# A change to a kernel

A Trainium2 kernel in raw Bass. Each change is traced through the code before it is run; then its result is given, and at the end why.

## The inputs

From the reference program:

~~~python
kernel_name = 'mk_prb_d1_jaxref_r8_58ccf2'
_drawn_inputs = setup_inputs
def setup_inputs(seed: int=0):
    np.random.seed(seed)
    _w = jnp.asarray
    def _L0_attn_setup():
        import jax, jax.numpy as jnp
        import numpy as np
        B, S, D = (2, 256, 256)
        N_HEADS, N_KV_HEADS = (16, 4)
        HEAD_DIM = D // N_HEADS
        def _apply_rope(xh, positions):
            Dh = xh.shape[-1]
            half = Dh // 2
            freqs = 1.0 / 10000.0 ** (jnp.arange(half, dtype=jnp.float32) / half)
            angles = positions[:, None].astype(jnp.float32) * freqs[None, :]
            cos, sin = (jnp.cos(angles), jnp.sin(angles))
            xp = xh.reshape(*xh.shape[:-1], half, 2)
            x0, x1 = (xp[..., 0], xp[..., 1])
            r0 = x0 * cos - x1 * sin
            r1 = x0 * sin + x1 * cos
            return jnp.stack([r0, r1], axis=-1).reshape(xh.shape)
        key = jax.random.key(seed)
        ks = jax.random.split(key, 5)
        x = jax.random.normal(ks[0], (B, S, D), dtype=jnp.float32)
        W_q = jax.random.normal(ks[1], (D, D), dtype=jnp.float32) * 0.02
        W_k = jax.random.normal(ks[2], (D, N_KV_HEADS * HEAD_DIM), dtype=jnp.float32) * 0.02
        W_v = jax.random.normal(ks[3], (D, N_KV_HEADS * HEAD_DIM), dtype=jnp.float32) * 0.02
        W_o = jax.random.normal(ks[4], (D, D), dtype=jnp.float32) * 0.02
        return {'x': x, 'W_q': W_q, 'W_k': W_k, 'W_v': W_v, 'W_o': W_o}
    _L0_attn_in = _L0_attn_setup()
    def _L0_ffn_setup():
        import jax, jax.numpy as jnp
        import numpy as np
        NUM_EXPERTS = 8
        TOP_K = 2
        HIDDEN = 256
        INTER = 256
        SWIGLU_LIMIT = 7.0
        BATCH, SEQ = (4, 256)
        key = jax.random.key(seed)
        k0, k1, k2, k3, k4 = jax.random.split(key, 5)
        x = jax.random.normal(k0, (BATCH, SEQ, HIDDEN), jnp.float32)
        Wr = jax.random.normal(k1, (HIDDEN, NUM_EXPERTS), jnp.float32) * 0.02
        Wg = jax.random.normal(k2, (NUM_EXPERTS, HIDDEN, INTER), jnp.float32) * 0.02
        Wu = jax.random.normal(k3, (NUM_EXPERTS, HIDDEN, INTER), jnp.float32) * 0.02
        Wd = jax.random.normal(k4, (NUM_EXPERTS, INTER, HIDDEN), jnp.float32) * 0.02
        return {'hidden_states': x, 'Wr': Wr, 'Wg': Wg, 'Wu': Wu, 'Wd': Wd}
    _L0_ffn_in = _L0_ffn_setup()
    _d = {'L0_attn_x': _L0_attn_in['x'], 'L0_attn_W_q': _L0_attn_in['W_q'], 'L0_attn_W_k': _L0_attn_in['W_k'], 'L0_attn_W_v': _L0_attn_in['W_v'], 'L0_attn_W_o': _L0_attn_in['W_o'], 'L0_ffn_Wr': _L0_ffn_in['Wr'], 'L0_ffn_Wg': _L0_ffn_in['Wg'], 'L0_ffn_Wu': _L0_ffn_in['Wu'], 'L0_ffn_Wd': _L0_ffn_in['Wd']}
    _x0 = _d['L0_attn_x']
    _d['L0_attn_x'] = jax.random.normal(jax.random.fold_in(jax.random.key(seed), 1), (2, 1024, 256), dtype=_x0.dtype)
    del _x0
    return _d
def setup_inputs(seed=0):
    import zlib
    import numpy as np
    out = dict(_drawn_inputs(seed))
    spreads = {}
    factors = {'L0_attn_W_q': 8.0,
     'L0_attn_W_k': 8.0,
     'L0_attn_W_v': 8.0,
     'L0_attn_W_o': 8.0,
     'L0_ffn_Wr': 5.458,
     'L0_ffn_Wg': 4.736,
     'L0_ffn_Wu': 4.683,
     'L0_ffn_Wd': 4.686}
    for name, (base, spread) in spreads.items():
        noise = np.random.default_rng([zlib.crc32(name.encode()), seed]).standard_normal(out[name].shape)
        drawn = base * np.exp(spread * noise) if base else spread * noise
        out[name] = jnp.asarray(drawn.astype(out[name].dtype))
    for name, factor in factors.items():
        out[name] = (out[name] * factor).astype(out[name].dtype)
    return out
~~~

## The kernel

This version passes the check below. Parts that the changes do not touch are left out, as marked.

~~~python
import math
from contextlib import ExitStack
import numpy as np
import concourse.bass as bass
from concourse import mybir
F32 = mybir.dt.float32
F32R = mybir.dt.float32r
BF16 = mybir.dt.bfloat16
I32 = mybir.dt.int32
U32 = mybir.dt.uint32
ALU = mybir.AluOpType
ACT = mybir.ActivationFunctionType
X_AXIS = mybir.AxisListType.X
P = 128
HD = 16
# ... lines 16 to 18 left out
def build(nc, x, w_q, w_k, w_v, w_o, w_r, w_g, w_u, w_d, cos_t, sin_t, out):
    B, S, D = x.shape
    C = D // P
    NH = w_q.shape[1] // HD
    KV = w_k.shape[1] // HD
    R = NH // KV
    E, _, F = w_g.shape
    NT = B * S // P
    ST_T = S // P
    G = B * KV
    HALF = S // 2
# ... lines 30 to 32 left out
    STACK = 4 * HD
    QUART = HALF // 2
    KCOLS = HALF + QUART
    SLOTS = 2 * NT + E - 1
    STEPS = R // 2 * QT
    TURN = 4
    NI = 4 * STEPS + 1
    NTAKEN = 3 * STEPS + 1
    NV = KV * HD + E
    assert C == 2 and R == 4 and KT == 8 and QT == 4 and E == 8 and HALF == 512 and F == 256
    assert B == 2 and TB * P == HALF
# ... lines 44 to 50 stand in the diff
        def sb(name, shape, dt=F32):
            return ctx.enter_context(nc.sbuf_tensor(name, shape, dt))
        def sem(name):
            return ctx.enter_context(nc.semaphore(name))
        big = sb("big", [P, E * C * 3 * F])
        wgu = big[:, 0:E * C * 2 * F].rearrange("p (e c n) -> p e c n", e=E, c=C)
        wdn = big[:, E * C * 2 * F:].rearrange("p (e c n) -> p e c n", e=E, c=C)
        KC = KV // 2
        attn_t = big[:, 0:KC * B * S].rearrange("p (c t) -> p c t", c=KC)
        probs = [big[:, KC * B * S + i * R * HALF:KC * B * S + (i + 1) * R * HALF]
# ... lines 61 to 63 left out
        xn_t = [sb(f"xn_t{k}", [P, C, HALF]) for k in range(2 * B)]
        wqk = sb("wqk", [P, C, (NH + KV) * HD])
        wvr = sb("wvr", [P, C, KV * HD + E])
        wo_s = sb("wo_s", [P, KV // 2, D])
        cos_s = sb("cos_s", [P, S])
        sin_s = sb("sin_s", [P, S])
        rope_a = [sb(f"rope_a{m}", [P, KCOLS]) for m in range(3)]
        rope_b = [sb(f"rope_b{m}", [P, HALF]) for m in range(3)]
# ... lines 72 to 77 stand in the diff
        rstd = [sb(f"rstd{h}", [P, TB]) for h in range(2)]
        neg_shift = [sb(f"neg_shift{h}", [P, TB]) for h in range(2)]
        eps = sb("eps", [P, 1])
        v_all = sb("v_all", [P, NT, KV * HD])
        ident = sb("ident", [P, P])
# ... lines 83 to 99 left out
        slot_no = sb("slot_no", [P, SLOTS, E])
        slot_ge = sb("slot_ge", [P, SLOTS, E])
        slot_e = sb("slot_e", [P, SLOTS])
        slot_ei = sb("slot_ei", [P, SLOTS], I32)
# ... lines 104 to 111 left out
        token_of = sb("token_of", [P, SLOTS], U32)
        token_part = sb("token_part", [P, SLOTS])
# ... lines 114 to 126 left out
        ka = [sb(f"ka{p}", [P, 2, HALF], F32R) for p in range(2)]
        kb = [sb(f"kb{p}", [P, 2, HALF], F32R) for p in range(2)]
# ... lines 129 to 136 left out
        gain = [xn_t[0][:, i, :] for i in range(2)]
        larger = xn_t[1][:, 0, :]
        in_row = spare.bitcast(BF16)[:, 0:2 * NT * P].rearrange("p (n w) -> p n w", w=P)
        in_tile = rope_low[:, :, :].rearrange("p m q -> p (m q)").bitcast(BF16)[:, 0:2 * NT * 2 * SLOTS].rearrange(
            "p (n s w) -> p n s w", s=2, w=SLOTS)
        hot_tile = spare.bitcast(BF16)[:, 2 * NT * P:2 * NT * (P + SLOTS)].rearrange("p (n w) -> p n w", w=SLOTS)
# ... lines 143 to 149 left out
        pj_ps = [[half_bank(i) for i in ((4, 5, 6) if k % 2 else (0, 1, 3))] for k in range(2 * B)]
        inverse_ps = half_bank(2)[:, 0:2 * SLOTS]
# ... lines 152 to 157 left out
        last_y_ps = gu_ps[SLOTS % 2][:, 0:D]
# ... lines 159 to 162 left out
        def side(o, s):
            return o.rearrange("p (n d) -> p n d", d=32)[:, :, HD * s:HD * (s + 1)]
# ... lines 165 to 170 left out
        stacks_padded = sem("stacks_padded")
# ... lines 172 to 180 left out
        pj_ready = sem("pj_ready")
        pj_copied = sem("pj_copied")
# ... lines 183 to 188 left out
        qk_stored = [sem(f"qk_stored{m}") for m in range(3)]
# ... lines 190 to 216 left out
        ka_loaded = [sem(f"ka_loaded{p}") for p in range(2)]
        kb_loaded = [sem(f"kb_loaded{p}") for p in range(2)]
        v_staged = sem("v_staged")
        mx_scored = sem("mx_scored")
        mx_taken = sem("mx_taken")
# ... lines 222 to 232 left out
        y_gathered = sem("y_gathered")
        mix = sem("mix")
        wo_ready = sem("wo_ready")
        fin_ready = sem("fin_ready")
        stored = [sem(f"stored{i}") for i in range(4)]
# ... lines 238 to 258 stand in the diff
                return []
            return list(range(4 * STEPS * n // SHARED, 4 * STEPS * (n + 1) // SHARED))
        def out_tiles(n):
            return (range(0, KT), range(KT, KT + QT), range(KT + QT, NT))[n]
        def first_use(k):
            return 4 * k + (k > 0)
        def scored(v, i):
            return NI * v + i + (1 if isinstance(v, int) and v == 0 and i < TURN else 0)
        def taken(v, n):
            return NTAKEN * v + n - 1 + (1 if isinstance(v, int) and v == 0 and n < TURN else 0)
# ... lines 269 to 276 left out
        def _(sp):
            for k in range(2 * B):
                sp.dma_start(xs[:, k * TB:(k + 1) * TB, :], xt[:, k * TB:(k + 1) * TB, :]).then_inc(x_loaded[k], 16)
            wo_rows = w_o.rearrange("(r c s d) n -> r s d c n", r=R, s=2, d=HD)
            with sp.Fori(0, E) as e:
                for c in range(C):
                    sp.dma_start(wgu[:, e, c, 0:F], w_g[e, c * P:(c + 1) * P, :]).then_inc(experts_loaded, 16)
                    sp.dma_start(wgu[:, e, c, F:2 * F], w_u[e, c * P:(c + 1) * P, :]).then_inc(experts_loaded, 16)
                    sp.dma_start(wdn[:, e, c, :], w_d[e, c * P:(c + 1) * P, :]).then_inc(experts_loaded, 16)
            for r in range(R):
                for s in range(2):
                    sp.dma_start(wo_s[32 * r + HD * s:32 * r + HD * (s + 1), :, :], wo_rows[r, s]).then_inc(wo_loaded, 16)
            def store_part(q):
                k, m = PARTS[q]
                n, done = q % 3, qk_stored[q % 3]
                b, cols = k // 2, slice(k % 2 * HALF, (k % 2 + 1) * HALF)
                sp.wait_ge(lo_ready, q + 1)
                if m < 2:
                    q_rows = q_hl[b, 8 * m:8 * m + 8, :, cols].rearrange("n (s d) q -> s n d q", s=2)
# ... lines 296 to 313 stand in the diff
                for s in heads:
                    for j in range(2):
# ... lines 316 to 353 stand in the diff
                if not last:
                    sp.wait_ge(mx_scored, NI * (2 * g + 2) - 1)
                    load_ka(g + 2, p)
                for h in range(2):
                    u = 2 * g + h
                    sp.wait_ge(mx_taken, taken(u + 2, TURN))
                    load_m(1 - h)
                    if not last:
                        sp.wait_ge(st_ready, 2 * KT * (u + 1))
                        load_q(g + 2, h, 2 * p + h)
            with sp.Fori(0, G // 2 - 1) as j:
# ... lines 365 to 367 left out
            sp.wait_ge(mx_taken, taken(2 * G, 1))
            load_m(1)
            for t in range(NT):
                sp.wait_ge(fin_ready, t + 1)
                sp.dma_start(out_t[:, t, :], fin[t % 4]).then_inc(stored[t % 4], 16)
            for i in range(4):
                sp.wait_ge(stored[i], 16 * NT // 4)
        @block.gpsimd
        def _(pool):
# ... lines 377 to 389 left out
            pool.iota(slot_no[:, :, :], pattern=[[1, SLOTS], [0, E]], base=0, channel_multiplier=0,
# ... lines 391 to 397 left out
            for p in range(2):
                pool.memset(v_st[p][:, :, HD + 1:], 0.0).then_inc(pool_made, 1)
                pool.memset(v_st[p][:, :, HD:HD + 1], 1.0).then_inc(pool_made, 1)
            pool.wait_ge(pool_made, 16)
            for m in ms:
                pool.memset(m[:, :, :].bitcast(F32), 0.0).then_inc(stacks_padded, 1)
            pool.memset(ones_r[:, :].bitcast(F32), 1.0).then_inc(stacks_padded, 1)
            for m in mx:
                pool.memset(m[:, 0:STEPS, 1:2], -FAR).then_inc(stacks_padded, 1)
# ... lines 407 to 411 left out
            def times_cos(q):
                (k, m), n, rows_q = PARTS[q], q % 3, part_rows(q)
                if not vector_cos(q):
                    pool.wait_ge(pj_copied, 3 * k + m + 1)
# ... lines 416 to 420 left out
            def times_sin(q):
                (k, m), n, rows_q = PARTS[q], q % 3, part_rows(q)
# ... lines 423 to 429 left out
            pool.tensor_tensor(in_tile[:, :, 0, :], hot_tile, tile_first[:, :].unsqueeze(2).to_broadcast([P, 2 * NT, SLOTS]),
                               ALU.mult).then_inc(in_tile_ready, 1)
            times_cos(2)
            pool.wait_ge(xn_stored, 16 * 2 * B)
            pool.wait_ge(tokens_ready, 1)
            for t in range(4):
                gather_rows(t)
                if t < AHEAD:
                    times_sin(t)
# ... lines 439 to 446 stand in the diff
            def stage_v(g, p):
                pool.tensor_copy(v_st[p][:, :, 0:HD],
                                 v_all[:, (g // KV) * ST_T:(g // KV + 1) * ST_T, (g % KV) * HD:(g % KV + 1) * HD]).then_inc(v_staged, 1)
            pool.wait_ge(vr_taken, 4 * B)
# ... lines 451 to 453 left out
            for i in range(4):
                pool.wait_ge(y_stored[i], 16 * len(range(i, SLOTS, 4)))
# ... lines 456 to 471 left out
            for u in range(2 * G - 1):
# ... lines 473 to 476 left out
                pool.tensor_tensor(side(o_n[h], g % 2), side(o_q, 0),
                                   rden[:, :].unsqueeze(2).to_broadcast([P, HALF // 32, HD]), ALU.mult).then_inc(divided, 1)
# ... lines 479 to 481 left out
                if g % 2 and g < G - 1:
                    pool.wait_ge(attn_ready, g + h)
                    q0 = g // KV * S + h * HALF
                    pool.tensor_copy(attn_t[:, g % KV // 2, q0:q0 + HALF], o_t[h]).then_inc(o_t_free, 1)
# ... lines 486 to 489 left out
        def _(act):
            def by_chunk(w):
                return w.rearrange("(c p) n -> p c n", p=P)
            act.dma_start(wvr[:, :, 0:KV * HD], by_chunk(w_v)).then_inc(small_loaded, 16)
            act.dma_start(wvr[:, :, KV * HD:], by_chunk(w_r)).then_inc(small_loaded, 16)
            act.dma_start(wqk[:, :, 0:NH * HD], by_chunk(w_q)).then_inc(small_loaded, 16)
            act.dma_start(wqk[:, :, NH * HD:], by_chunk(w_k)).then_inc(small_loaded, 16)
            act.dma_start(cos_s[:, :], cos_t).then_inc(small_loaded, 16)
            act.dma_start(sin_s[:, :], sin_t).then_inc(small_loaded, 16)
            def copy_columns(k):
                for c in range(C):
                    act.wait_ge(tr_ready, C * k + c + 1)
                    act.activation(xn_t[k][:, c, :], tr_ps[c], ACT.Copy).then_inc(xn_t_ready, 1)
# ... lines 503 to 506 left out
            for k in range(2 * B):
# ... lines 508 to 511 left out
                    last = act.activation(xn[:, k * TB + j, :], xs[:, k * TB + j, :], ACT.Identity,
                                          bias=neg_shift[k % 2][:, j:j + 1], scale=rstd[k % 2][:, j:j + 1])
                last.then_inc(xn_ready, 1)
                if k:
                    copy_columns(k - 1)
# ... lines 517 to 527 stand in the diff
                n, rows_q = q % 3, part_rows(q)
                act.wait_ge(rope_done, q + 1)
                if q >= 3:
                    act.wait_ge(qk_stored[n], stored_before(q))
                act.activation(rope_hi[n][0:rows_q, 0:part_cols(q)], rope_a[n][0:rows_q, 0:part_cols(q)],
                               ACT.Copy).then_inc(hi_ready, 1)
# ... lines 534 to 541 left out
            def expert(t, i, first=False, last=False, beside=()):
                first_gains(beside[0:1])
                act.wait_ge(gu_ready, t + 1)
                act.activation(act_g[i], gu_ps[i][:, 0:F], ACT.Silu).then_inc(silu_ready, 1)
                if not last:
                    act.wait_ge(xt_ready, t + 2)
                    act.activation(rows_t[1 - i].rearrange("p c n -> p (c n)"), xt_ps[1 - i],
                                   ACT.Copy).then_inc(rows_t_ready, 1)
                if not first:
                    act.wait_ge(ht_ready, t)
                    act.activation(act_t[1 - i].rearrange("p c n -> p (c n)"), ht_ps[1 - i],
                                   ACT.Copy).then_inc(act_t_ready, 1)
                first_gains(beside[1:])
            act.wait_ge(xt_ready, 1)
            act.activation(rows_t[0].rearrange("p c n -> p (c n)"), xt_ps[0],
# ... lines 557 to 568 stand in the diff
            def exps(u, first=False, ahead=True):
                for kt in range(KT):
                    s = KT * u + kt
                    if not first or kt >= 2:
                        act.wait_ge(products_done, s - 1)
                    for j in range(2):
                        act.wait_ge(st_ready, 2 * s + j + 1)
                        act.activation(probs[kt % 2][:, 2 * j:2 * j + 2, :].rearrange("p r q -> p (r q)"),
                                       st_ps[j][:, :], ACT.Exp, scale=1.0 / math.sqrt(HD)).then_inc(exp_done, 1)
# ... lines 578 to 585 left out
        def _(dve):
            dve.sem_inc(o_free, 1)
            for b in range(B):
# ... lines 589 to 612 left out
            for b in range(B):
                for h in range(2):
# ... lines 615 to 617 left out
                    vr = vr_ps[k][:, 0:TB * (KV * HD + E)].rearrange("p (t n) -> p t n", t=TB)
                    nc.vector.tensor_copy(v_all[:, t0:t0 + TB, :], vr[:, :, 0:KV * HD]).then_inc(vr_taken, 1)
                    nc.vector.tensor_copy(logits[:, t0:t0 + TB, :], vr[:, :, KV * HD:]).then_inc(vr_taken, 1)
# ... lines 621 to 626 left out
            dve.wait_ge(vr_taken, 4 * B)
            numbers = expert_no[:, 0:NT, :]
            def pick(lg, k):
                link(nc.vector.tensor_reduce(top[:, k, :], lg[:, :, :], X_AXIS, ALU.max))
                link(nc.vector.tensor_tensor(cand[:, :, :], lg[:, :, :],
                                             top[:, k, :].unsqueeze(2).to_broadcast([P, NT, E]), ALU.is_ge))
# ... lines 633 to 635 left out
                link(nc.vector.tensor_tensor(onehot[:, k, :, :], cand[:, :, :],
                                             choice[:, k, :].unsqueeze(2).to_broadcast([P, NT, E]), ALU.is_equal))
# ... lines 638 to 646 left out
            src, step = 0, 1
            while step < 2 * NT:
                a, z = sums[src], sums[1 - src]
                nc.vector.tensor_copy(z[:, 0:step, :], a[:, 0:step, :])
                link(nc.vector.tensor_tensor(z[:, step:, :], a[:, step:, :], a[:, 0:2 * NT - step, :], ALU.add))
                src, step = 1 - src, 2 * step
            incl = sums[src]
            link(nc.vector.tensor_tensor(over[:, :, :], incl[:, 2 * NT - 1, :].unsqueeze(2).to_broadcast([P, E, NT]),
# ... lines 655 to 668 left out
            link(nc.vector.tensor_tensor(totals[:, :, :], totals[:, :, :],
                                         n_tiles[:, :].unsqueeze(1).to_broadcast([P, 2 * NT, E]), ALU.add))
# ... lines 671 to 678 left out
            dve.wait_ge(xn_stored, 16 * 2 * B)
            dve.wait_ge(tr_ready, C * 2 * B)
            nc.vector.tensor_tensor(hot_tile, place_tile[:, :].unsqueeze(2).to_broadcast([P, 2 * NT, SLOTS]),
                                    slot_no[:, :, 0].unsqueeze(1).to_broadcast([P, 2 * NT, SLOTS]),
                                    ALU.is_equal).then_inc(hot_tile_ready, 1)
            for i in range(4):
                n = slice(8 * i, 8 * (i + 1))
                nc.vector.tensor_tensor(in_row[:, n, :],
                                        place_row[:, n].unsqueeze(2).to_broadcast([P, 8, P]),
                                        row_no[:, :].unsqueeze(1).to_broadcast([P, 8, P]), ALU.is_equal).then_inc(in_row_ready, 1)
            def rope_sum(q):
                if 1 <= q <= NP:
                    n, rows_q = (q - 1) % 3, part_rows(q - 1)
                    dve.wait_ge(cos_done, q)
                    dve.wait_ge(sin_done, q)
                    added = nc.vector.tensor_tensor(rope_a[n][0:rows_q, 0:HALF], rope_a[n][0:rows_q, 0:HALF],
                                                    rope_b[n][0:rows_q, :], ALU.add)
                    if PARTS[q - 1][1] < 2:
                        added.then_inc(rope_done, 1)
                    else:
                        added.then_inc(k_summed, 1)
                        dve.wait_ge(k_summed, sum(PARTS[o][1] == 2 for o in range(q)))
                        nc.vector.tensor_tensor(rope_a[n][0:rows_q, HALF:KCOLS], rope_a[n][0:rows_q, 0:QUART],
                                                rope_a[n][0:rows_q, QUART:HALF], ALU.subtract).then_inc(rope_done, 1)
            def rope_step(q):
                if 2 <= q <= NP + 1:
                    n, rows_q = (q - 2) % 3, part_rows(q - 2)
                    dve.wait_ge(hi_ready, q - 1)
                    dve.wait_ge(rope_done, q - 1)
                    if q >= 5:
                        dve.wait_ge(qk_stored[n], stored_before(q - 2))
                    cols_q = part_cols(q - 2)
                    nc.vector.tensor_tensor(rope_lo[n][0:rows_q, 0:cols_q], rope_a[n][0:rows_q, 0:cols_q],
# ... lines 712 to 721 stand in the diff
                                             [d ^ 1 for d in range(32)]).then_inc(swapped, 1)
                    if vector_cos(q):
                        dve.wait_ge(hi_ready, q - 2)
                        dve.wait_ge(lo_ready, q - 2)
                        nc.vector.tensor_tensor(rope_a[n][0:rows_q, 0:HALF], projected(k, m)[0:rows_q, :],
                                                cos_s[0:rows_q, k % 2 * HALF:(k % 2 + 1) * HALF], ALU.mult).then_inc(cos_done, 1)
            rope_step(0)
            link(nc.vector.tensor_tensor(slot_ge[:, :, :], ends[:, :].unsqueeze(1).to_broadcast([P, SLOTS, E]),
# ... lines 730 to 733 left out
            link(nc.vector.tensor_copy(token_part[:, :], inverse_ps[:, 0:SLOTS]))
            nc.vector.tensor_tensor(token_of[:, :], inverse_ps[:, SLOTS:], token_part[:, :], ALU.add).then_inc(tokens_ready, 1)
# ... lines 736 to 739 left out
            for q in range(1, AHEAD):
                rope_sum(q)
                rope_step(q)
            def take_a(v, h, k):
                i = first_use(k) + 1
                dve.wait_ge(mx_scored, scored(v, i))
                nc.vector.reduce_max(mx[h][:, STEPS + k, 0:1], mx_ps[i % 3], axis=X_AXIS).then_inc(mx_taken, 1)
            def take_b(v, h, k):
                i = first_use(k) + 2
                dve.wait_ge(mx_scored, scored(v, i))
                nc.vector.reduce_max(mx[h][:, STEPS + k, 1:2], mx_ps[i % 3], axis=X_AXIS).then_inc(mx_taken, 1)
                dve.wait_ge(mx_scored, scored(v, i + 1))
                dve.wait_ge(gain_ready, STEPS * v + k + 1)
                nc.vector.tensor_tensor_reduce(larger, mx_ps[(i + 1) % 3], gain[k % 2], scale=1.0, scalar=-FAR,
                                               op0=ALU.add, op1=ALU.max,
                                               accum_out=mx[h][:, k, 0:1]).then_inc(mx_taken, 1)
            def join_maxima(v, h):
                dve.wait_ge(mx_taken, taken(v, NTAKEN))
                nc.vector.tensor_reduce(neg_mx[:, :], mx[h][:, :, :], X_AXIS, ALU.max, negate=True).then_inc(neg_mx_ready, 1)
            def split_maxima(v, h, i, sent):
                dve.wait_ge(mx_scored, i)
                if sent is not None:
                    dve.wait_ge(m_loaded[h], sent)
                turned = mx_ps[TURN % 3][0:R * QT, 0:P]
                nc.vector.tensor_copy(m_hi[h][:, :], turned).then_inc(m_hi_ready, 1)
                dve.wait_ge(m_hi_ready, v + 1)
                nc.vector.tensor_tensor(m_lo[h][:, :], turned, m_hi[h][:, :].bitcast(F32), ALU.subtract).then_inc(mx_taken, 1)
            def first_max(n):
# ... lines 768 to 770 left out
                else:
                    take_b(v, v, k)
                    if v and k == 0:
                        split_maxima(0, 0, scored(1, TURN), None)
                    if k == STEPS - 1:
                        join_maxima(v, v)
            def expert(t, i):
                dve.wait_ge(silu_ready, t + 1)
                nc.vector.tensor_scalar(act_g[i], act_g[i], CLAMP, -CLAMP, ALU.min, ALU.max).then_inc(clip_done, 1)
                dve.wait_ge(clip_done, t + 1)
                nc.vector.tensor_tensor(act_h[i], gu_ps[i][:, F:2 * F], act_g[i], ALU.mult).then_inc(act_ready, 1)
            def take_y(t, q, i, stores, y=None):
                dve.wait_ge(y_ready, t + 1)
# ... lines 784 to 803 stand in the diff
                dve.wait_ge(products_done, KT * (u + 1))
                if not first:
                    dve.wait_ge(divided, u)
                nc.vector.transpose(o_q, o_ps).then_inc(o_free, 1)
            def invert_sums(u):
                dve.wait_ge(o_free, u + 2)
                nc.vector.reciprocal(rden[:, :], o_q.rearrange("p (n d) -> p n d", d=32)[:, :, HD]).then_inc(rden_ready, 1)
# ... lines 811 to 814 left out
            def group(g, p, first=False):
                for h in range(2):
                    u = 2 * g + h
                    begun = first and h == 0
                    for k in range(STEPS):
# ... lines 820 to 827 left out
                        if k == 0:
                            split_maxima(u + 1, 1 - h, scored(u + 2, TURN), None if begun else 64 * (g + h))
                    turn_output(u, first and h == 0)
            for g in range(G - 1):
                group(g, g % 2, first=g == 0)
# ... lines 833 to 847 left out
            nc.vector.transpose(attn_t[:, KC - 1, (B - 1) * S:(B - 1) * S + HALF], o_n[0]).then_inc(attn_ready, 1)
# ... lines 849 to 852 left out
            nc.vector.tensor_tensor(side(o_n[1], 1), side(o_q, 0),
                                    rden[:, :].unsqueeze(2).to_broadcast([P, HALF // 32, HD]), ALU.mult).then_inc(divided, 1)
            dve.wait_ge(divided, u + 2)
            nc.vector.transpose(attn_t[:, KC - 1, (B - 1) * S + HALF:B * S], o_n[1]).then_inc(attn_ready, 1)
            finish(2)
        @block.tensor
        def _(pe):
# ... lines 860 to 872 left out
            for k in range(2 * B):
                if k < 2 * B - 1:
                    columns(k + 1)
                pe.wait_ge(xn_t_ready, C * (k + 1))
                for j in range(TB):
                    for c in range(C):
                        last = mm(vr_ps[k][:, j * NV:(j + 1) * NV], xn_t[k][:, c, j * P:(j + 1) * P], wvr[:, c, :],
                                  start=(c == 0), stop=(c == C - 1))
                last.then_inc(vr_ready, 1)
            def queries_keys(k, parts=(0, 1, 2)):
                for m in parts:
                    rows_m = (P, P, KV * HD)[m]
                    if k >= 2:
                        pe.wait_ge(pj_copied, 3 * (k - 2) + m + 1)
                    for c in range(C):
                        last = mm(pj_ps[k][m][0:rows_m, :], wqk[:, c, m * P:m * P + rows_m], xn_t[k][:, c, :],
                                  start=(c == 0), stop=(c == C - 1))
                    last.then_inc(pj_ready, 1)
            pe.wait_ge(vr_taken, 4 * B)
# ... lines 892 to 896 left out
            for k in range(1, 2 * B - 1):
                queries_keys(k)
            queries_keys(2 * B - 1, [0])
# ... lines 900 to 906 left out
            queries_keys(2 * B - 1, [1, 2])
            def score_first(v, q, p, k, ready=None):
                i, j, rows = first_use(k), k // QT, slice(k % QT * P, (k % QT + 1) * P)
                if ready is not None:
                    pe.wait_ge(mx_taken, ready)
                low, high = mx_ps[i % 3], mx_ps[(i + 1) % 3]
                mm(low.rearrange("p (c n) -> p c n", c=2), qs[q][0:STACK, j, rows], ka[p][0:STACK, :, QUART:HALF],
                   start=True, stop=True).then_inc(mx_scored, 1)
                mm(high.rearrange("p (c n) -> p c n", c=2), qs[q][STACK:P, j, rows], ka[p][STACK:P, :, 0:QUART],
                   start=True, stop=True).then_inc(mx_scored, 1)
            def score_second(v, q, p, k, ready):
                i, j, rows = first_use(k) + 2, k // QT, slice(k % QT * P, (k % QT + 1) * P)
                if ready is not None:
                    pe.wait_ge(mx_taken, ready)
                pe.wait_ge(gain_ready, STEPS * v + k + 1)
                high, low = mx_ps[i % 3], mx_ps[(i + 1) % 3]
                mm(high.rearrange("p (c n) -> p c n", c=2), qs[q][STACK:P, j, rows], ka[p][STACK:P, :, QUART:HALF],
                   start=True, stop=True).then_inc(mx_scored, 1)
                mm(low.rearrange("p (c n) -> p c n", c=2), qs[q][0:STACK, j, rows], ka[p][0:STACK, :, 0:QUART],
                   start=True, stop=True).then_inc(mx_scored, 1)
            def before_first(v, k):
                if k == 0:
                    return taken(v, 0)
                return taken(v, took_b0(0) if k == 1 else took_b1(k - 1))
            def before_second(v, k):
                if k == 0:
                    return taken(v, 0)
                return taken(v, TURN if k == 1 else took_b0(k - 1))
            def turn_maxima(v, ready):
                pe.wait_ge(neg_mx_ready, v + 1)
                pe.wait_ge(mx_taken, ready)
                nc.tensor.transpose(mx_ps[TURN % 3][0:R * QT, 0:P], neg_mx[:, :], ident[:, :]).then_inc(mx_scored, 1)
            def first_max(n):
# ... lines 940 to 944 left out
                else:
                    score_second(v, v, 0, k, before_second(v, k) if v or k else None)
                    if v and k == 0:
                        turn_maxima(0, taken(1, took_a(0)))
            expert_reg = [pe.alloc_register(f"expert{i}") for i in range(4)]
# ... lines 950 to 970 left out
            def down(t, i, reused, y=None):
# ... lines 972 to 975 left out
                for c in range(C):
                    last = mm(y_ps[i % 2] if y is None else y, act_t[i % 2][:, c, :], wdn[:, e, c, :], start=(c == 0), stop=(c == C - 1))
                last.then_inc(y_ready, 1)
            def expert(t, i, loads, first=False, last=False, beside=()):
                def products(n):
                    for x in n:
                        first_max(x)
                products(beside[0:1])
                gate_up(t, i)
                if not last:
                    load_expert(t + 1, (i + 1) % 4)
                if not first:
                    act_columns(t - 1, i - 1, not isinstance(t, int) or t >= 2)
                if not last:
                    pe.wait_ge(rows_loaded[(i + 1) % 4], loads)
                    to_columns(t + 1, (i + 1) % 4)
                products(beside[1:])
                if not isinstance(t, int) or t >= 2:
                    down(t - 2, (i - 2) % 4, not isinstance(t, int) or t >= 3)
            pe.wait_ge(experts_known, 1)
            load_expert(0, 0)
# ... lines 997 to 1009 stand in the diff
            def scores(q, v, p, kt, s, j):
                if s is not None:
                    pe.wait_ge(exp_done, 2 * (s - 1) + j + 1)
                out = [st_ps[j][:, i * HALF:(i + 1) * HALF] for i in range(2)]
                half = [slice(STACK * i, STACK * (i + 1)) for i in range(2)]
                keys = slice(kt % QT * P, (kt % QT + 1) * P)
                for i in range(2):
                    mm(out[i], ones_r[half[i], :], ms[v][half[i], j, :], start=True, stop=False)
                for i in range(2):
                    last = mm(out[i], kb[p][half[i], kt // QT, keys], qs[q][half[i], j, :], start=False, stop=True)
                last.then_inc(st_ready, 1)
            def values(p, kt, s, u):
                pe.wait_ge(exp_done, 2 * (s + 1))
                if kt == 0:
                    pe.wait_ge(o_free, u + 1)
                for r in range(R):
# ... lines 1026 to 1032 stand in the diff
            scores(0, 0, 0, 0, None, 1)
            def project_tile(t, chunks):
                for c in chunks:
                    if c == 0:
                        if t >= 3:
                            pe.wait_ge(fin_ready, t - 2)
                        if t == 0:
                            pe.wait_ge(wo_loaded, 16 * 2 * R)
                            pe.wait_ge(o_t_free, 2 + 2 * (G - 2) // 2)
                            pe.wait_ge(mx_taken, taken(2 * G, 1))
# ... lines 1043 to 1054 left out
            def group(g, p, last):
                for h in range(2):
                    u = 2 * g + h
                    ahead = 2 * (1 - p) + h
                    for kt in range(KT):
                        s = KT * u + kt
                        if not last:
# ... lines 1062 to 1075 stand in the diff
                                scores(2 * p + h, h, p, kt + 1, s + 1, j)
                            elif h == 0:
                                scores(2 * p + 1, 1, p, 0, s + 1, j)
                            elif not last:
                                scores(2 * (1 - p), 0, 1 - p, 0, s + 1, j)
                        if not last:
                            score_second(u + 2, ahead, 1 - p, kt, before_second(u + 2, kt))
                            if kt == 0:
                                turn_maxima(u + 1, taken(u + 2, took_a(0)))
# ... lines 1085 to 1099 left out
def rope_tables(seq):
    half = HD // 2
    freqs = (np.float32(1.0) / np.power(np.float32(10000.0), np.arange(half, dtype=np.float32) / np.float32(half))).astype(np.float32)
    angles = np.arange(seq, dtype=np.float32)[:, None] * freqs[None, :]
    dims = np.arange(P) % HD
# ... lines 1105 to 1110 left out
def kernel(**inputs):
# ... lines 1112 to 1117 left out
    args = [nc.dram_tensor(n, a.shape, F32, kind="ExternalInput").ap() for n, a in arrays.items()]
    out = nc.dram_tensor("out", arrays["in_L0_attn_x"].shape, F32, kind="ExternalOutput").ap()
# ... lines 1120 to 1122 left out
~~~

## The check

Each version is built for the chip and then run in the instruction-level simulator with its race detector on. The run must end, and the outputs must be finite and agree with the reference within bounds. A version can fail by a data race, a semaphore race, a deadlock, NaN or inf, wrong values, a read of memory that it has not written, or a refusal by the build. The simulator fills memory that was never written with NaN and refuses most reads of bytes that still belong to an earlier tile.

## Change 1, to the kernel above

~~~diff
--- before.py
+++ after.py
@@ -44,7 +44,7 @@
     xt = x.rearrange("b (t p) d -> p (b t) d", p=P)
     out_t = out.rearrange("b (t p) d -> p (b t) d", p=P)
     q_hl = nc.dram_tensor("q_hl", [B, NH, 2 * HD, S], F32, kind="Internal").ap()
-    k_st = nc.dram_tensor("k_st", [B, KV, STACK, 2, KCOLS], F32, kind="Internal").ap()
+    k_hl = nc.dram_tensor("k_hl", [B, KV, 2 * HD, 2, KCOLS], F32, kind="Internal").ap()
     xn_d = nc.dram_tensor("xn_d", [NT * P, D], F32, kind="Internal").ap()
     rows_out = nc.dram_tensor("rows_out", [SLOTS * P, D], F32, kind="Internal").ap()
     with ExitStack() as ctx:
@@ -72,6 +72,7 @@
         rope_hi = [sb(f"rope_hi{m}", [P, KCOLS], F32R) for m in range(3)]
         rope_low = sb("rope_low", [P, 3, KCOLS], F32R)
         rope_lo = [rope_low[:, m, :] for m in range(3)]
+        last_k = sb("last_k", [P, HALF])
         stats = [sb(f"stats{h}", [P, TB, 6]) for h in range(2)]
         mean_var = [sb(f"mean_var{h}", [P, TB, 2]) for h in range(2)]
         std = [sb(f"std{h}", [P, TB]) for h in range(2)]
@@ -238,21 +239,26 @@
         BLOCKS = 2 * B
         PARTS = [(k, 2) for k in range(BLOCKS - 1)] + [(k, m) for k in range(BLOCKS) for m in range(2)] + [(BLOCKS - 1, 2)]
         NP = len(PARTS)
-        VECTOR_COS = (3, 5, 7)
+        VECTOR_COS = (3, 5, 7, 9, 11)
         AHEAD = 2
+        PART_SLOTS = (0, 2, 4, 6, 8, 10, 12, 16, 20, 24, 28, 32)
+        EARLY_PARTS = 7
+        FIRST_LOAD = 15
         def part_rows(q):
             return P if PARTS[q][1] < 2 else KV * HD
         def part_cols(q):
             return HALF if PARTS[q][1] < 2 else KCOLS
         def vector_cos(q):
-            return PARTS[q][0] == BLOCKS - 1 or q in VECTOR_COS
+            return q in VECTOR_COS
         def projected(k, m):
-            if k == BLOCKS - 1:
-                return pj_ps[k][m]
-            return xn_t[k][:, m, :] if m < 2 else rope_hi[k][:, 0:HALF].bitcast(F32)
+            if m < 2:
+                return xn_t[k][:, m, :]
+            return last_k if k == BLOCKS - 1 else rope_hi[k][:, 0:HALF].bitcast(F32)
         def stored_before(q):
-            return sum(32 if PARTS[o][1] < 2 else 64 for o in range(q % 3, q, 3))
-        SHARED = 21
+            return sum(32 for o in range(q % 3, q, 3))
+        def part_at(t):
+            return PART_SLOTS.index(t) if t in PART_SLOTS else None
+        SHARED = 20
         def shared_with(t):
             n = t - (SLOTS - SHARED)
             if n < 0:
@@ -296,18 +302,12 @@
                     sp.dma_start(q_rows[0], rope_hi[n][:, 0:HALF].bitcast(F32)).then_inc(done, 16)
                     sp.dma_start(q_rows[1], rope_lo[n][:, 0:HALF].bitcast(F32)).then_inc(done, 16)
                 else:
-                    for j, half in enumerate((rope_hi, rope_hi, rope_lo, rope_lo)):
-                        sp.dma_start(k_st[b, :, HD * j:HD * (j + 1), k % 2, :],
+                    for j, half in enumerate((rope_hi, rope_lo)):
+                        sp.dma_start(k_hl[b, :, HD * j:HD * (j + 1), k % 2, :],
                                      half[n][0:KV * HD, :].bitcast(F32)).then_inc(done, 16)
             def store_y(t, i):
                 sp.wait_ge(y_copied, t + 1)
                 sp.dma_start(rows_out[bass.ts(t, P), :], y_s[i]).then_inc(y_stored[i], 16)
-            for q in range(NP):
-                store_part(q)
-                if q >= 2:
-                    store_y(q - 2, (q - 2) % 4)
-            for t in range(NP - 2, NP):
-                store_y(t, t % 4)
             def load_q(g, h, i, heads=(0, 1)):
                 b, kv = g // KV, g % KV
                 src = q_hl[b].rearrange("(r k) d q -> k d r q", k=KV)[kv][:, :, h * HALF:(h + 1) * HALF]
@@ -316,38 +316,53 @@
                         rows_from = STACK * s + 2 * HD * j
                         sp.dma_start(qs[i][rows_from:rows_from + 2 * HD, :, :].bitcast(F32),
                                      src[:, s::2, :]).then_inc(q_loaded[i], 16)
+            def twice(g, j, half, cols):
+                src = k_hl[g // KV, g % KV, HD * j:HD * (j + 1), half, cols]
+                return src.unsqueeze(0).to_broadcast([2, HD, cols.stop - cols.start])
             def load_ka(g, p):
-                src = k_st[g // KV, g % KV]
-                sp.dma_start(ka[p][0:STACK, :, :].bitcast(F32), src[:, :, QUART:KCOLS]).then_inc(ka_loaded[p], 16)
-                sp.dma_start(ka[p][STACK:P, :, :].bitcast(F32), src[:, :, 0:HALF]).then_inc(ka_loaded[p], 16)
+                for half in range(2):
+                    for j in range(2):
+                        low, high = 2 * HD * j, STACK + 2 * HD * j
+                        sp.dma_start(ka[p][low:low + 2 * HD, half, :].bitcast(F32),
+                                     twice(g, j, half, slice(QUART, KCOLS))).then_inc(ka_loaded[p], 16)
+                        sp.dma_start(ka[p][high:high + 2 * HD, half, :].bitcast(F32),
+                                     twice(g, j, half, slice(0, HALF))).then_inc(ka_loaded[p], 16)
             def load_kb(g, p):
-                src = k_st[g // KV, g % KV]
-                for s in range(2):
-                    sp.dma_start(kb[p][STACK * s:STACK * (s + 1), :, :].bitcast(F32),
-                                 src[:, :, 0:HALF]).then_inc(kb_loaded[p], 16)
+                for half in range(2):
+                    for j in range(4):
+                        sp.dma_start(kb[p][2 * HD * j:2 * HD * (j + 1), half, :].bitcast(F32),
+                                     twice(g, j % 2, half, slice(0, HALF))).then_inc(kb_loaded[p], 16)
             def load_m(i):
                 for s in range(2):
                     for row, part in ((STACK * s, m_hi), (STACK * s + 1, m_lo)):
                         sp.dma_start(ms[i][row:row + 1, :, :].rearrange("o j (t c) -> o (j t) c", c=P).bitcast(F32),
                                      part[i][STEPS * s:STEPS * (s + 1), :].bitcast(F32)).then_inc(m_loaded[i], 16)
+            for t in range(SLOTS + 2):
+                q = part_at(t)
+                if q is not None:
+                    store_part(q)
+                n = t - FIRST_LOAD
+                if n == 0:
+                    for m in range(3):
+                        sp.wait_ge(qk_stored[m], sum(32 for o in range(m, EARLY_PARTS, 3)))
+                    load_ka(0, 0)
+                elif n == 1:
+                    load_q(0, 0, 0)
+                elif n in (2, 3):
+                    load_q(0, 1, 1, [n - 2])
+                elif n == 4:
+                    load_ka(1, 1)
+                elif n == 5:
+                    load_kb(0, 0)
+                elif n in (6, 7, 8, 9):
+                    load_q(1, (n - 6) // 2, 2 + (n - 6) // 2, [n % 2])
+                if t == SLOTS - 4:
+                    sp.wait_ge(mx_taken, taken(1, TURN))
+                    load_m(0)
+                if t >= 2:
+                    store_y(t - 2, (t - 2) % 4)
             for m in range(3):
                 sp.wait_ge(qk_stored[m], stored_before(NP + m))
-            for t in range(NP, SLOTS):
-                if t == SLOTS - 7:
-                    sp.wait_ge(mx_taken, taken(1, TURN))
-                    load_m(0)
-                n = t - NP
-                if n == 0:
-                    load_ka(0, 0)
-                elif n in (1, 2, 3, 4):
-                    load_q(0, (n - 1) // 2, (n - 1) // 2, [(n - 1) % 2])
-                elif n == 5:
-                    load_ka(1, 1)
-                elif n == 6:
-                    load_kb(0, 0)
-                elif n in (7, 8, 9, 10):
-                    load_q(1, (n - 7) // 2, 2 + (n - 7) // 2, [(n - 7) % 2])
-                store_y(t, t % 4)
             def period(g, p, last):
                 sp.wait_ge(st_ready, 2 * KT * 2 * g + 1)
                 load_kb(g + 1, 1 - p)
@@ -439,8 +454,8 @@
             for t in range(4, SLOTS):
                 pool.wait_ge(xt_ready, t - 3)
                 gather_rows(t)
-                q = t - 4 + AHEAD
-                if q < NP:
+                if part_at(t - 4) is not None and part_at(t - 4) + AHEAD < NP:
+                    q = part_at(t - 4) + AHEAD
                     if q >= 3:
                         times_cos(q)
                     times_sin(q)
@@ -517,11 +532,13 @@
             copy_columns(2 * B - 1)
             act.wait_ge(diff_ready, 1)
             act.activation(gate_t[:, 1, :], gate_t[:, 0, :], ACT.Exp).then_inc(gate_exp, 1)
-            for k in range(BLOCKS - 1):
+            def copy_projected(k):
                 act.wait_ge(pj_ready, 3 * (k + 1))
                 for m in range(3):
                     rows_m = (P, P, KV * HD)[m]
                     act.activation(projected(k, m)[0:rows_m, :], pj_ps[k][m][0:rows_m, :], ACT.Copy).then_inc(pj_copied, 1)
+            for k in range(BLOCKS - 1):
+                copy_projected(k)
             act.wait_ge(hot_tile_ready, 1)
             act.activation(in_tile[:, :, 1, :], hot_tile, ACT.Copy, scale=partition_no[:, 0:1]).then_inc(in_tile_ready, 1)
             def high_part(q):
@@ -557,12 +574,11 @@
                            ACT.Copy).then_inc(rows_t_ready, 1)
             for q in range(AHEAD - 1):
                 high_part(q)
-            for t in range(NP):
-                expert(t, t % 2, first=t == 0)
-                if t + AHEAD - 1 < NP:
-                    high_part(t + AHEAD - 1)
-            for t in range(NP, SLOTS):
-                expert(t, t % 2, last=t == SLOTS - 1, beside=shared_with(t))
+            copy_projected(BLOCKS - 1)
+            for t in range(SLOTS):
+                expert(t, t % 2, first=t == 0, last=t == SLOTS - 1, beside=shared_with(t))
+                if part_at(t) is not None and part_at(t) + AHEAD - 1 < NP:
+                    high_part(part_at(t) + AHEAD - 1)
             act.wait_ge(ht_ready, SLOTS)
             act.activation(act_t[(SLOTS - 1) % 2].rearrange("p c n -> p (c n)"), ht_ps[(SLOTS - 1) % 2],
                            ACT.Copy).then_inc(act_t_ready, 1)
@@ -712,10 +728,7 @@
                                             rope_hi[n][0:rows_q, 0:cols_q].bitcast(F32), ALU.subtract).then_inc(lo_ready, 1)
                 if q < NP:
                     (k, m), n, rows_q = PARTS[q], q % 3, part_rows(q)
-                    if k < BLOCKS - 1:
-                        dve.wait_ge(pj_copied, 3 * k + m + 1)
-                    else:
-                        dve.wait_ge(pj_ready, 3 * k + m + 1)
+                    dve.wait_ge(pj_copied, 3 * k + m + 1)
                     if q >= 3:
                         dve.wait_ge(rope_done, q - 2)
                     nc.vector.stream_shuffle(rope_b[n][0:rows_q, :], projected(k, m)[0:rows_q, :],
@@ -784,20 +797,18 @@
                 if stores is not None:
                     dve.wait_ge(y_stored[q], stores)
                 nc.vector.tensor_copy(y_s[q], y_ps[i] if y is None else y).then_inc(y_copied, 1)
-            for t in range(NP):
-                expert(t, t % 2)
-                if t >= 2:
-                    take_y(t - 2, (t - 2) % 4, t % 2, 16 * ((t - 2) // 4) if t >= 6 else None)
-                rope_sum(t + AHEAD)
-                rope_step(t + AHEAD)
-            for t in range(NP, SLOTS):
+            for t in range(SLOTS):
                 todo = shared_with(t)
                 for n in todo[0:1]:
                     first_max(n)
                 expert(t, t % 2)
                 for n in todo[1:]:
                     first_max(n)
-                take_y(t - 2, (t - 2) % 4, t % 2, 16 * ((t - 2) // 4))
+                if t >= 2:
+                    take_y(t - 2, (t - 2) % 4, t % 2, 16 * ((t - 2) // 4) if t >= 6 else None)
+                if part_at(t) is not None:
+                    rope_sum(part_at(t) + AHEAD)
+                    rope_step(part_at(t) + AHEAD)
             for t in range(SLOTS - 2, SLOTS):
                 take_y(t, t % 4, t % 2, 16 * (t // 4), last_y_ps if t == SLOTS - 1 else None)
             def turn_output(u, first=False):
@@ -997,13 +1008,12 @@
             pe.wait_ge(experts_loaded, 16 * 3 * C * E)
             pe.wait_ge(rows_loaded[0], 16)
             to_columns(0, 0)
-            for t in range(NP):
-                expert(t, t % 4, 16 * ((t + 1) // 4 + 1), first=t == 0)
-            pe.wait_ge(stacks_padded, 5)
-            for t in range(NP, SLOTS):
+            for t in range(SLOTS):
                 if t == SLOTS - SHARED:
-                    pe.wait_ge(ka_loaded[0], 32)
-                expert(t, t % 4, 16 * ((t + 1) // 4 + 1), last=t == SLOTS - 1, beside=shared_with(t))
+                    pe.wait_ge(stacks_padded, 5)
+                    pe.wait_ge(pj_copied, 3 * BLOCKS)
+                    pe.wait_ge(ka_loaded[0], 128)
+                expert(t, t % 4, 16 * ((t + 1) // 4 + 1), first=t == 0, last=t == SLOTS - 1, beside=shared_with(t))
             act_columns(SLOTS - 1, (SLOTS - 1) % 4)
             down(SLOTS - 2, (SLOTS - 2) % 4, True)
             down(SLOTS - 1, (SLOTS - 1) % 4, False, last_y_ps)
@@ -1026,7 +1036,7 @@
                     last = mm(o_ps[32 * r:32 * (r + 1), :], v_st[p][:, kt, :], probs[kt % 2][:, r, :],
                               start=(kt == 0), stop=(kt == KT - 1))
                 last.then_inc(products_done, 1)
-            pe.wait_ge(kb_loaded[0], 32)
+            pe.wait_ge(kb_loaded[0], 128)
             pe.wait_ge(m_loaded[0], 64)
             scores(0, 0, 0, 0, None, 0)
             pe.wait_ge(y_copied, SLOTS)
@@ -1062,14 +1072,14 @@
                             if kt == 0:
                                 pe.wait_ge(q_loaded[ahead], 64 * ((g - p) // 2 + p) + 64)
                                 if h == 0:
-                                    pe.wait_ge(ka_loaded[1 - p], 32 * ((g - p) // 2 + p) + 32)
+                                    pe.wait_ge(ka_loaded[1 - p], 64 * ((g - p) // 2 + p) + 128)
                             score_first(u + 2, ahead, 1 - p, kt, before_first(u + 2, kt))
                         if last and h == 0 and kt == 0:
                             turn_maxima(u + 1, taken(u + 2, 0))
                         if kt == KT - 1 and h == 0:
                             pe.wait_ge(m_loaded[1], 64 * (g + 1))
                         if kt == KT - 1 and h == 1 and not last:
-                            pe.wait_ge(kb_loaded[1 - p], 32 * ((g - p) // 2 + p) + 32)
+                            pe.wait_ge(kb_loaded[1 - p], 64 * ((g - p) // 2 + p) + 128)
                             pe.wait_ge(m_loaded[0], 64 * (g + 2))
                         for j in range(2):
                             if kt < KT - 1:
~~~

### Trace

1. The diff, in order.
- DRAM `k_st` (64 rows) becomes `k_hl` (32 rows); SBUF `last_k` [128, 512] is added.
- `VECTOR_COS` gains 9 and 11. `PART_SLOTS`, `EARLY_PARTS`, `FIRST_LOAD` and `part_at` are new. `projected`, `stored_before` and `SHARED` (21 to 20) change.
- SP: each key part is stored with 2 DMAs instead of 4. `twice` is added, `load_ka` and `load_kb` are rewritten, and the stores and loads go into one slot loop.
- Pool, ACT and DVE: the rope parts move to `PART_SLOTS`, and `copy_projected(3)` is added.
- PE: one slot loop, with waits on `stacks_padded`, `pj_copied` and `ka_loaded[0]` at 128. The `kb_loaded` and `ka_loaded` thresholds in `group` change.

2. Key storage. Rows 0:16 of `k_hl` are high parts and rows 16:32 low parts, each of 768 columns. `twice` gives [2, 16, 512], which is 32 rows of 512. In `load_ka`, `low = 2 * HD * j` puts high at rows 0:32 and low at 32:64. The second stack starts at 64 and has the same order. The old four copies were high, high, low, low, so the contents agree. Columns `QUART:KCOLS` are 256:768, 512 wide. The stores already match a [128, 512] tile with a [8, 16, 512] pattern, so the split leading dimension has a precedent in form. The source broadcast is allowed: the Trainium skill's DMA page permits a source to repeat an element.

3. Store counts. A key part now adds 2 * 16 = 32, as a query part does, so `sum(32 ...)` is exact. NP = 3 + 8 + 1 = 12 and `PART_SLOTS` has 12 entries. At t = 15 the stores issued are those of slots 0, 2, 4, 6, 8, 10, 12: seven parts, equal to `EARLY_PARTS`. The waits are 96 on semaphore 0 (q = 0, 3, 6), 64 on 1 and 64 on 2, all full counts. Parts 0, 1 and 3 to 6 are all that batch 0 needs, and the early loads touch only groups 0 and 1, both in batch 0. No early read is left unordered.

4. Rope timing. At part 0, DVE runs `rope_sum(2)` and `rope_step(2)`, which finish part 1 and give the low part of 0. ACT then runs `high_part(1)`, and SP stores part 0. Part 6 is handled at slot 12 in the same way. At part 10 (slot 28), `rope_sum(12)` finishes part 11. At part 11 (slot 32), `rope_step(13)` makes its low part. All twelve are produced.

5. Does `copy_projected(3)` overwrite an operand? It waits for `pj_ready` 12, after the matmuls that read `xn_t[3]`. K goes into `last_k`, written in rows 0:64 before `rope_step` reads it, and every rope step waits for `3 * k + m + 1` on `pj_copied`. PE's `queries_keys(3)` precedes its experts and does not need ACT beyond earlier copies, so no cycle appears. PE waits for `pj_copied` 12 before sharing begins at t = 39 - 20 = 19.

6. Can the slot loop stall? SP reaches t = 35 having issued stores for y up to 32, then waits for `taken(1, TURN)` = 25 + 3 = 28. `first_max` has 32 units over 20 slots. The unit for v = 1, k = 0 lies near unit 18, hence around slot 30. DVE there needs only stores of tiles below 28, already issued. The new position does not block. `gain` and `larger` reuse `xn_t[0]` and `xn_t[1]` from slot 19, while parts 3 to 6 are finished with by slot 12.

7. Increments per load. `load_ka`: 2 halves, 2 values of `j`, 2 DMAs, each `.then_inc(ka_loaded[p], 16)`: 8 * 16 = 128. `load_kb`: 2 halves times 4 times 16 = 128. The first-load waits, `pe.wait_ge(ka_loaded[0], 128)` and `pe.wait_ge(kb_loaded[0], 128)`, are full.

8. Are the waits in `group` full too? The text is `64 * ((g - p) // 2 + p) + 128`. Before, it was `32 * (...) + 32` with 32 per load, so the bracket counts earlier loads.
- g = 0, p = 0: bracket 0, threshold 128 on buffer 1, one load: full.
- g = 1, p = 1: bracket 1, threshold 192 on buffer 0. Loads for groups 0 and 2 bring 256. Short by 64, four DMAs.
- g = 2, p = 0: bracket 1, threshold 192 on buffer 1, needed 256.
- g = 6, p = 0: bracket 3, threshold 320, needed 512, while 384 was already there after three loads. That wait holds before the fourth load starts.

The same numbers hold for `kb_loaded`.

9. Does another wait close it? Before `ka`, PE waits for `q_loaded[ahead]`, whose DMAs SP issues after `load_ka(g + 2, p)`. The Trainium skill's DMA page says that completion is not FIFO per issuing engine and that only the full count shows landed data. SP nowhere waits for `ka_loaded` or `kb_loaded` in the printed lines. For `kb` the next waits are on `m_loaded`, other DMAs of the same queue. None of these waits makes the short waits on `ka_loaded` and `kb_loaded` full.

10. What kind of failure follows? At g = 1, eight DMAs each add 16 to a base of 128, unordered among themselves. Threshold 192 is met by any four of the eight, so which rows have landed is not determined. The wait itself is the ambiguous place. The matmul in `score_first(u + 2, ahead, 1 - p, ...)`, reading all rows of `ka[0]`, is not ordered after the remaining four writes by this wait. On real timing the loads may well finish early, so wrong values are less likely than a detector report. First loads are fully awaited, so no NaN is suggested.

11. Space: `last_k` adds 2 KiB per partition. The total cannot be formed, as allocations are left out.

12. Weighing. The slot schedule, storage layout and early loads hold. The short thresholds in `group` are reached on every schedule from g = 1. They should be reported first as a wait that different DMA increments can satisfy, with a data race on `ka` or `kb` as the close alternative naming of the same fault.

Verdict before the run: it fails with a semaphore race (chance of passing: 4 in 100).

### Result

The version failed with a semaphore race.

~~~text
SemaphoreRace: PE (I-7761) waits for semaphore $167 ka_loaded0 >= 192, which can be met by SP (I-359) (incremented it to 144), SP (I-362) (incremented it to 160), SP (I-367) (incremented it to 176), SP (I-372) (incremented it to 192) and also by SP (I-377) (incremented it to 208), SP (I-382) (incremented it to 224), SP (I-387) (incremented it to 240), SP (I-392) (incremented it to 256): on hardware the wait may pass after either.
~~~

## Trying a fix

Step 8 found this fault. Here `ka_loaded0 >= 192` is its g = 1 wait: the first load leaves 128, SP's increments to 144 through 256 are the second load's eight DMAs, and any four suffice. Each earlier load must count 128, also for `kb_loaded`.

~~~diff
--- before.py
+++ after.py
@@ -1073,5 +1073,5 @@
                                 pe.wait_ge(q_loaded[ahead], 64 * ((g - p) // 2 + p) + 64)
                                 if h == 0:
-                                    pe.wait_ge(ka_loaded[1 - p], 64 * ((g - p) // 2 + p) + 128)
+                                    pe.wait_ge(ka_loaded[1 - p], 128 * ((g - p) // 2 + p) + 128)
                             score_first(u + 2, ahead, 1 - p, kt, before_first(u + 2, kt))
                         if last and h == 0 and kt == 0:
@@ -1080,5 +1080,5 @@
                             pe.wait_ge(m_loaded[1], 64 * (g + 1))
                         if kt == KT - 1 and h == 1 and not last:
-                            pe.wait_ge(kb_loaded[1 - p], 64 * ((g - p) // 2 + p) + 128)
+                            pe.wait_ge(kb_loaded[1 - p], 128 * ((g - p) // 2 + p) + 128)
                             pe.wait_ge(m_loaded[0], 64 * (g + 2))
                         for j in range(2):
~~~

With 128 per earlier load the thresholds become 128, 256, 384 and 512, each the full count of the load about to be read, so no subset of DMAs satisfies them. Four loads per buffer reach 512, so no wait asks for more than arrives. The next load of a buffer follows PE's use of it through `mx_scored` or `st_ready`. What remains is a second fault in the moved schedule, hidden because the run stopped early. Chance of passing: 85 in 100.

The patched version passed the check.

The pass confirms that full counts on both semaphores cure the fault; the patched version was not run on a chip. The run does not prove the `kb_loaded` hunk alone, since only `ka_loaded` was reported. The patch gives up nothing of the change: PE merely waits for all eight DMAs of the load it is about to read. The second fault that the forecast feared did not show.

## Why change 1 failed

The deciding rule, from the Trainium skill's page "DMA: Bandwidth & Descriptors", is that DMAs of one issuing engine do not complete in order, so only the full count shows that a load has landed. The earlier kernel kept it: 32 per load beside `32 * (...) + 32`.

By itself, the short wait does not show that all rows of `ka[0]` have landed.

The trace in hindsight. The forecast was right. Step 8 decided it, with step 7 giving the count per load and step 10 the four-of-eight reading; the message bears out what they say of `ka_loaded[0]` at g = 1. The pass of the patched version closes, in the simulator, the doubts of steps 2 to 6 about storage layout, early loads, part timing and the slot loop, and the space doubt of step 11. That no run reported `kb_loaded` says nothing against step 8's last line, because the first run stopped at `ka_loaded`. Step 9 rests partly on SP lines that are left out. The fix's count of four loads per buffer does too, since the calls of `period` on SP and of `group` on PE are not printed.

To carry over. When a load is split into more DMAs on one semaphore, recompute both the constant and the per-load multiplier of every wait, and check the second load of each buffer, since the first can be right while later thresholds fall short.
